# A change to a kernel

A Trainium2 kernel in raw Bass. Each change is traced through the code before it is run; then its result is given, and at the end why.

## The inputs

From the reference program:

~~~python
kernel_name = 'mk_metaformer_d1_conv_nhwc256_r4_3808c6'
~~~

The reference program's inputs, by name, type and shape:

~~~text
x: float32 [4, 32, 32, 64]
L0_conv_ln_g: float32 [64]
L0_conv_ln_b: float32 [64]
L0_conv_in_proj_w: float32 [256, 64]
L0_conv_conv_w: float32 [128, 4]
L0_conv_conv_b: float32 [128]
L0_conv_x_proj_w: float32 [36, 128]
L0_conv_dt_proj_w: float32 [128, 4]
L0_conv_dt_proj_b: float32 [128]
L0_conv_A_log: float32 [128, 16]
L0_conv_D: float32 [128]
L0_conv_out_proj_w: float32 [64, 128]
L0_conv_proj_w: float32 [64, 64]
L0_conv_proj_b: float32 [64]
L0_conv_skip_scale: float32 [1]
L0_ffn_gate_w: float32 [64, 8]
L0_ffn_gate_b: float32 [8]
L0_ffn_w1: float32 [8, 64, 256]
L0_ffn_b1: float32 [8, 256]
L0_ffn_w2: float32 [8, 256, 64]
L0_ffn_b2: float32 [8, 64]
~~~

## The kernel

This version passes the check below. Parts that the changes do not touch are left out, as marked.

~~~python
from contextlib import ExitStack
import concourse.bass as bass
from concourse import mybir
ALU = mybir.AluOpType
ACT = mybir.ActivationFunctionType
AX = mybir.AxisListType.X
F32 = mybir.dt.float32
BF16 = mybir.dt.bfloat16
I32 = mybir.dt.int32
P = 128
B, H, W, C = 4, 32, 32, 64
L = H * W
T = L // P
DI = 2 * C
N = 16
R = 4
TAPS = 4
HALF = 512
E, F = 8, 256
CAP = (B * L * 5 // 4 + E - 1) // E
ET = CAP // P
LN_C_EPS, LN_EPS = 1e-6, 1e-5
R_RES, R_PRB, R_ID, ROW = C, 2 * C, 2 * C + 1, 2 * C + 2
UNITS = [(b, 0, T) for b in range(B - 1)] + [(B - 1, 0, T // 2), (B - 1, T // 2, T // 2)]
V = len(UNITS)
CARRY = V - 2
NOWHERE = 1 << 20
BC_ALONE = 16
CSLOTS = 4
class Chain:
    def __init__(self, eng, sem, turn, steps):
        self.eng, self.sem, self.base, self.steps, self.n = eng, sem, turn * steps, steps, 0
    def __call__(self, ins):
        self.n += 1
        assert self.n <= self.steps
        ins.then_inc(self.sem, 1)
        self.eng.wait_ge(self.sem, self.base + self.n)
    def end(self):
        assert self.n == self.steps, (self.n, self.steps)
def metaformer_layer(nc, x, ln_g, ln_b, in_proj_w, conv_w, conv_b, x_proj_w, dt_proj_w, dt_proj_b, A_log,
# ... lines 41 to 43 left out
    out_dram = out_rows.rearrange("(b t p) c -> b p t c", b=B, p=P)
    slots_dram = nc.dram_tensor("slots", (E * CAP, ROW), F32, kind="Internal").ap()
    bc_rows = nc.dram_tensor("bc_rows", (B, 2 * N, L), F32, kind="Internal").ap()
    with ExitStack() as ctx:
        def sb(name, shape, dt=F32):
            return ctx.enter_context(nc.sbuf_tensor(name, shape, dt))
        def sem(name):
            return ctx.enter_context(nc.semaphore(name))
        Bp = ctx.enter_context(nc.psum_tensor("Bp", [P, L], F32))
        Cp = ctx.enter_context(nc.psum_tensor("Cp", [P, L], F32))
        Yp = ctx.enter_context(nc.psum_tensor("Yp", [P, L], F32))
        M0 = ctx.enter_context(nc.psum_tensor("M0", [P, HALF], F32))
        M1 = ctx.enter_context(nc.psum_tensor("M1", [P, HALF], F32))
        ident = sb("ident", [P, P])
# ... lines 58 to 61 left out
        ids = sb("ids", [P, B, T], I32)
# ... lines 63 to 92 left out
        w1s = sb("w1s", [P, E, F])
        w2s = sb("w2s", [P, E, 2, C])
        b1r = sb("b1r", [2 * E, P])
        b1c = sb("b1c", [P, 2 * E])
        b2s = sb("b2s", [P, E, C])
        tapA = sb("tapA", [P, P])
        tapB = sb("tapB", [P, P])
        wzT = sb("wzT", [C, P])
        bcT = sb("bcT", [P, 4, 2 * N])
# ... lines 102 to 105 left out
        PW = sb("PW", [C + 1, C])
# ... lines 107 to 109 left out
        delta = sb("delta", [P, L])
# ... lines 111 to 122 left out
        csb = sb("csb", [P, CSLOTS, L])
        bsb = sb("bsb", [P, CSLOTS, L])
        yt = sb("yt", [P, L])
        yt_free = yt
        bs = sb("bs", [P, 25, T])
        y2 = sb("y2", [P, T, C])
        sq = sb("sq", [P, T, C])
        cg = sb("cg", [P, T, C])
# ... lines 131 to 136 left out
        oh = sb("oh", [P, E, T], BF16)
        earlier = sb("earlier", [P, E, T], BF16)
        slot = sb("slot", [P, 2, T], I32)
        fill = sb("fill", [P, ROW])
        def within(buf, start, *dims):
            size = 1
            for d in dims:
                size *= d
            flat = buf[:, :, :].rearrange("p a l -> p (a l)")[:, start:start + size]
            names = "abcd"[:len(dims)]
            if len(dims) == 1:
                return flat
            return flat.rearrange(f"p ({' '.join(names)}) -> p {' '.join(names)}",
                                  **{k: d for k, d in zip(names[1:], dims[1:])})
# ... lines 151 to 156 left out
        xe = [rows4[:, i] for i in range(4)] + [rows3[:, i] for i in range(3)] + [rows1[:, 0]]
        xT = within(prod, 0, 2, CAP)
        h0 = within(prod, 2 * CAP, 2, CAP)
        h1 = within(prod, 4 * CAP, 2, CAP)
        ye = within(dA, 0, 4, ET, C)
        yo = within(dA, 4 * ET * C, 2, ET, C)
        fin = within(dA, 2 * L, ET, C).bitcast(I32)
        x_first, x_rest = sem("x_first"), sem("x_rest")
        w_first, w_in, late_in = sem("w_first"), sem("w_in"), sem("late_in")
        pool_const, pool_init = sem("pool_const"), sem("pool_init")
        taps_done = sem("taps_done")
# ... lines 168 to 176 left out
        s_mul, s_dA, s_scan, s_pP, s_sum, s_hl = map(sem, "s_mul s_dA s_scan s_pP s_sum s_hl".split())
        (b_yg, b_op, b_sq, b_y2, b_var, b_rs, b_n2, b_tr, b_n2T, b_pr, b_t1, b_tr3, b_h3T, b_lg, b_cg, b_var3, b_rs3,
         b_lgt, b_h3, b_ld, b_ex, b_oh, b_base, b_acc, b_pos, b_prb, b_ids, b_idx, b_dve, b_dve2, b_dve3, b_res,
         b_sent) = map(sem, (
             "b_yg b_op b_sq b_y2 b_var b_rs b_n2 b_tr b_n2T b_pr b_t1 b_tr3 b_h3T b_lg b_cg b_var3 b_rs3 "
             "b_lgt b_h3 b_ld b_ex b_oh b_base b_acc b_pos b_prb b_ids b_idx b_dve b_dve2 b_dve3 b_res b_sent").split())
        fill_done = sem("fill_done")
        e_in = [sem(f"e_in{e}") for e in range(E)]
        e_out = [sem(f"e_out{i}") for i in range(2)]
        e_zero, e_tr, e_xT, e_up, e_h0, e_h1, e_dn, e_y, e_yo, e_dve, e_diff = map(sem, (
            "e_zero e_tr e_xT e_up e_h0 e_h1 e_dn e_y e_yo e_dve e_diff").split())
        def at(buf, b):
            return buf[:, b % 2, :]
        def at_half(buf, b, q):
            return buf[:, b % 2, q * HALF:(q + 1) * HALF]
        def at_tiles(buf, b):
            return buf[:, bass.ds(b, 1), :, :].rearrange("p b t c -> p (b t) c")
        def over(col, n):
            return col.unsqueeze(2).broadcast_to([P, col.shape[1], n])
        def first(b):
            return isinstance(b, int) and b == 0
        def last(v):
            return v == V - 1
        def span(v):
            return slice(UNITS[v][1] * P, (UNITS[v][1] + UNITS[v][2]) * P)
        def halves(v):
            return [q for q in range(2) if UNITS[v][1] <= 4 * q < UNITS[v][1] + UNITS[v][2]]
        def quads(v):
            return sum(UNITS[i][2] // 4 for i in range(v))
        def sent(v):
            return 16 + 16 * sum(UNITS[i][2] for i in range(v))
        def rows(v):
            return rows_[:, v % 2]
        def work(i, nt):
            return M0[:, i * T * E:i * T * E + nt * E].rearrange("p (t e) -> p t e", e=E)
        def column(i, nt):
            return M0[:, 6 * T * E + i * T:6 * T * E + i * T + nt]
        def tiles(psum, n, k=T):
            return psum.rearrange("p (t c) -> p t c", t=k)[:, :, 0:n]
        HB = [slice(0, HALF), slice(HALF, L)]
# ... lines 217 to 226 left out
        def _(sp):
            sp.dma_start(xs_in[:, 0], x_dram[0]).then_inc(x_first, 16)
            for dst, src in ((wi[:, :, :], in_proj_w.rearrange("(h p) c -> p h c", p=P)), (cw[:, :], conv_w),
                             (gcol[:, :], ln_g.unsqueeze(1)), (bcol[:, :], ln_b.unsqueeze(1)),
                             (cb[:, :], conv_b.unsqueeze(1))):
                sp.dma_start(dst, src).then_inc(w_first, 16)
            for dst, src in ((dtb[:, :], dt_proj_b.unsqueeze(1)),
                             (xbc[:, :], x_proj_w[R:R + 2 * N, :]), (xdt[:, :], x_proj_w[0:R, :]),
                             (dtw[:, :], dt_proj_w), (alog[:, :], A_log), (Dcol[:, :], D.unsqueeze(1)),
                             (wo[:, :], out_proj_w), (pw[:, :], proj_w), (pb[:, :], proj_b.unsqueeze(0)),
                             (skcol[:, :], skip_scale.unsqueeze(0).broadcast_to([P, 1])),
                             (gw[:, :], gate_w), (gb[:, :], gate_b.unsqueeze(0).broadcast_to([P, E])),
                             (b1r[:, :], b1.rearrange("e (h f) -> (e h) f", h=2))):
                sp.dma_start(dst, src).then_inc(w_in, 16)
            sp.dma_start(xs_in[:, 1:B], x_dram[1:B].rearrange("b p t c -> p b t c")).then_inc(x_rest, 16)
            for dst, src in ((w1s[0:C, :, :], w1.rearrange("e c f -> c e f")),
                             (w2s[:, :, :, :], w2.rearrange("e (h f) c -> f e h c", h=2)),
                             (b2s[:, :, :], b2.unsqueeze(0).broadcast_to([P, E, C]))):
                sp.dma_start(dst, src).then_inc(late_in, 16)
            def store_rows(s):
                sp.wait_ge(f_row, 2 * s + 2)
                sp.dma_start(bc_rows[s], bcs[0:2 * N, s % 2, :]).then_inc(bc_stored, 16)
            def bring_B(v, n):
                k, b, c = N * v + n, UNITS[v][0], span(v)
                if k >= CSLOTS:
                    sp.wait_ge(s_mul, k - CSLOTS + 1)
                sp.dma_start(bsb[:, k % CSLOTS, c], bc_rows[b, n:n + 1, c].broadcast_to([P, c.stop - c.start])
                             ).then_inc(b_in[k % CSLOTS], 16)
            def bring_C(v, n):
                k, b, c = N * v + n, UNITS[v][0], span(v)
                if k >= CSLOTS:
                    sp.wait_ge(s_pP, k - CSLOTS + 1)
                sp.dma_start(csb[:, k % CSLOTS, c], bc_rows[b, N + n:N + n + 1, c].broadcast_to([P, c.stop - c.start])
                             ).then_inc(c_in[k % CSLOTS], 16)
            def store_residual(v):
                b, t0, nt = UNITS[v]
                sp.wait_ge(b_t1, v + 1)
                sp.dma_start(out_dram[b, :, t0:t0 + nt, :], rows(v)[:, 0:nt, R_RES:R_RES + C]).then_inc(b_res, 16)
            store_rows(0)
            for v in range(V):
                sp.wait_ge(bc_stored, 16 * (UNITS[v][0] + 1))
                bring_B(v, 0)
                bring_B(v, 1)
                for n in range(N):
                    bring_C(v, n)
                    if n + 2 < N:
                        bring_B(v, n + 2)
                    if n == 12 and v + 1 < B:
                        store_rows(v + 1)
                    if n == 11 and v:
                        store_residual(v - 1)
            store_residual(V - 1)
            sp.wait_ge(b_sent, sent(V))
            for e in range(E):
                sp.dma_start(xe[e], slots_dram[e * CAP:(e + 1) * CAP, :].rearrange("(k p) r -> p k r", p=P)
                             ).then_inc(e_in[e], 16)
        @block.gpsimd
        def _(pool):
            po = nc.gpsimd
            po.memset(ident[:, :], 0.0).then_inc(pool_init, 1)
            po.memset(tri[:, :], 1.0).then_inc(pool_init, 1)
            po.memset(ones[:, :], 1.0)
# ... lines 289 to 329 left out
            def scan(v, n):
                k, c = N * v + n, span(v)
                pool.wait_ge(c_in[k % CSLOTS], 16 * (k // CSLOTS + 1))
                pool.wait_ge(s_scan, k + 1)
                if k >= 4:
                    pool.wait_ge(s_sum, k - 3)
                po.tensor_tensor(prod[:, k % 4, c], h[:, k % 3, c], csb[:, k % CSLOTS, c], ALU.mult).then_inc(s_pP, 1)
            def front(f, n):
                if n == 13:
                    pool.wait_ge(f_ln, f + 1)
                    po.tensor_tensor(tabs[:, :], yt_free[:, :], tabs[:, :], ALU.subtract).then_inc(f_less, 1)
                    po.tensor_tensor(trel[:, :], trel[:, :], at(du, f), ALU.add).then_inc(f_high, 1)
            def back(v, n):
                b, t0, nt = UNITS[v]
                if n == 13:
                    if v:
                        m = UNITS[v - 1][2]
                        pool.wait_ge(b_pos, v)
                        po.tensor_tensor(earlier[:, :, 0:m], earlier[:, :, 0:m], oh[:, :, 0:m], ALU.add).then_inc(b_acc, 1)
                    if v >= 2:
                        pool.wait_ge(b_sent, sent(v - 1))
                    po.tensor_copy(rows(v)[:, 0:nt, R_ID:R_ID + 1].bitcast(I32),
                                   ids[:, b, t0:t0 + nt].unsqueeze(2)).then_inc(b_ids, 1)
            def scatter(v, t0, t1):
                if t0 == 0:
                    pool.wait_ge(b_sent, sent(v))
                pool.wait_ge(b_idx, v + 1)
                pool.wait_ge(b_h3, v + 1)
                pool.wait_ge(b_prb, v + 1)
                pool.wait_ge(b_ids, v + 1)
                for t in range(t0, t1):
                    po.indirect_dma_start(slots_dram[:, :], bass.IndirectOffsetOnAxis(ap=slot[:, v % 2, t:t + 1], axis=0),
                                          rows(v)[:, t, :], None, bounds_check=last_slot,
                                          oob_is_err=False).then_inc(b_sent, 16)
            last_slot = po.to_reg(E * CAP - 1)
            input_norm(0, 0, 1)
# ... lines 366 to 373 left out
                        front(v + 1, n)
                    scan(v, n)
            scatter(V - 2, 0, UNITS[V - 2][2])
            for n in range(16):
                back(V - 1, n)
            scatter(V - 1, 0, UNITS[V - 1][2])
            pool.wait_ge(b_res, 16 * V)
            for e in range(E):
                pool.wait_ge(e_yo, e + 1)
                for k in range(ET):
                    po.indirect_dma_start(out_rows, bass.IndirectOffsetOnAxis(
                        ap=xe[e][:, k, R_ID:R_ID + 1].bitcast(I32), axis=0), yo[:, e % 2, k, :], None,
                        bounds_check=B * L - 1, oob_is_err=False).then_inc(e_out[e % 2], 16)
            for i in range(2):
                pool.wait_ge(e_out[i], 16 * ET * len(range(i, E, 2)))
        @block.scalar
        def _(act):
            ac = nc.scalar
            def act_set():
                ac.preload_act_table_set("natural_log_exp_and_others")
            def front(f, n):
# ... lines 395 to 442 left out
                if first(f) and n in (10, 11):
                    act.wait_ge(f_dt, n - 9)
                    ac.activation(tabs[:, HB[n - 10]], bank(f, "step", n - 10), ACT.Abs,
                                  bias=dtb[:, :]).then_inc(f_abs, 1)
                if first(f) and n == 11:
                    act.drain()
                    ac.activation(at(du, f), tabs[:, :], ACT.Exp, scale=-1.0).then_inc(f_exp, 1)
                if first(f) and n == 12:
                    act.wait_ge(f_one, 1)
                    ac.activation(tabs[:, :], h[:, 0, :], ACT.Ln).then_inc(f_ln, 1)
                    ac.activation(te[:, :], at(du, f), ACT.Square, scale=0.5 ** 0.5)
                    ac.activation(small[:, :], at(du, f), ACT.Relu, scale=-255.0 * 1024.0,
                                  bias=edge[:, :]).then_inc(f_sq, 1)
                if not first(f) and n in (10, 11):
                    q = n - 10
                    act.wait_ge(f_dt, 2 * f + q + 1)
                    ac.activation(tabs[:, HB[q]], bank(f, "step", q), ACT.Abs, bias=dtb[:, :])
                    ac.activation(trel[:, HB[q]], bank(f, "step", q), ACT.Relu, bias=dtb[:, :]).then_inc(f_am, 1)
                if not first(f) and n == 11:
                    act.drain()
                    if f >= 2:
                        act.wait_ge(s_mul, 16 * (f - 1))
                    ac.activation(at(du, f), tabs[:, :], ACT.Exp, scale=-1.0)
                    act.drain()
# ... lines 467 to 474 left out
            def decay(v, n):
                k, c = N * v + n, span(v)
                if k >= 3:
                    act.wait_ge(s_scan, k - 2)
                ac.activation(dA[:, k % 3, c], delta[:, c], ACT.Exp, scale=aneg[:, n:n + 1]).then_inc(s_dA, 1)
            def carry(n):
                k = N * CARRY + n
                act.wait_ge(s_scan, k + 1)
                ac.activation(hl[:, n:n + 1], h[:, k % 3, HALF - 1:HALF], ACT.Copy).then_inc(s_hl, 1)
            def inverse_root(o, nt):
                ac.activation(bs[:, o + 1, 0:nt], bs[:, o, 0:nt], ACT.Ln, scale=1.0 / C, bias=eps5[:, 0:1])
                act.drain()
                return ac.activation(bs[:, o + 2, 0:nt], bs[:, o + 1, 0:nt], ACT.Exp, scale=-0.5)
            def back(v, n):
                nt = UNITS[v][2]
                if n == 2:
                    act.wait_ge(b_op, v + 1)
                    ac.activation(sq[:, 0:nt, :], tiles(M0[:, 0:nt * C], C, nt), ACT.Square).then_inc(b_sq, 1)
                    if not last(v):
                        ac.activation(y2[:, 0:nt, :], tiles(M0[:, 0:nt * C], C, nt), ACT.Copy).then_inc(b_y2, 1)
                if n == 3:
                    act.wait_ge(b_var, v + 1)
                    inverse_root(0, nt).then_inc(b_rs, 1)
                    if not last(v):
                        act.drain()
                        for t in range(nt):
                            ins = ac.activation(n2[:, t, 0:C], y2[:, t, :], ACT.Copy, scale=bs[:, 2, t:t + 1])
                        ins.then_inc(b_n2, 1)
                if n in (5, 6) and n - 5 < nt // 4:
                    q = n - 5
                    act.wait_ge(b_tr, quads(v) + q + 1)
                    ac.activation(bT[:, HB[q]], M1[0:C + 1, :], ACT.Copy).then_inc(b_n2T, 1)
                if n in (8, 9) and n - 8 < nt // 4:
                    q = n - 8
                    act.wait_ge(b_tr3, quads(v) + q + 1)
                    ac.activation(bT[0:C, HB[q]], M1[0:C, :], ACT.Copy).then_inc(b_h3T, 1)
                if n in (10, 11) and n - 10 < nt // 4:
                    q = n - 10
                    act.wait_ge(b_lg, quads(v) + q + 1)
                    src = tiles(M1[:, 0:4 * C], C, 4)
                    ac.activation(sq[:, 4 * q:4 * q + 4, :], src, ACT.Square)
                    ac.activation(cg[:, 4 * q:4 * q + 4, :], src, ACT.Copy).then_inc(b_cg, 1)
                if n == 13:
                    act.wait_ge(b_var3, v + 1)
                    inverse_root(10, nt).then_inc(b_rs3, 1)
                    if not last(v):
                        act.drain()
                        if v >= 2:
                            act.wait_ge(b_sent, sent(v - 1))
                        for t in range(nt):
                            ins = ac.activation(rows(v)[:, t, 0:C], cg[:, t, :], ACT.Copy, scale=bs[:, 12, t:t + 1])
                        ins.then_inc(b_h3, 1)
                if n == 15:
                    act.wait_ge(b_ld, v + 1)
                    ac.activation(lex[:, 0:nt, :], ld[:, 0:nt, :], ACT.Exp).then_inc(b_ex, 1)
                    act.wait_ge(b_oh, v + 1)
                    ac.activation(bs[:, 23, 0:nt], bs[:, 21, 0:nt], ACT.Copy, scale=-float(CAP),
                                  bias=float(E * CAP)).then_inc(b_base, 1)
            ac.preload_act_table(ACT.Silu)
            def input_norm(k, b0, b1):
                act.wait_ge(n_xm, k + 1)
                ac.activation(squares[:, b0 * T:b1 * T, :], fz[:, b0:b1].rearrange("p b t c -> p (b t) c"),
                              ACT.Square).then_inc(n_sq, 1)
# ... lines 538 to 560 left out
                        front(v + 1, n)
                    if v and n >= 8:
                        back(v - 1, n)
            for n in range(16):
                back(V - 1, n)
            def channels(e):
                act.wait_ge(e_tr, e + 1)
                if e >= 2:
                    act.wait_ge(e_up, 2 * (e - 1))
                ac.activation(xT[0:C, e % 2, :], Bp[0:C, 0:CAP], ACT.Copy).then_inc(e_xT, 1)
            channels(0)
            for e in range(E):
                act.wait_ge(e_up, 2 * e + 1)
                if e >= 2:
                    act.wait_ge(e_dn, e - 1)
                ac.activation(h0[:, e % 2, :], Cp[:, 0:CAP], ACT.Relu, bias=b1c[:, 2 * e:2 * e + 1]).then_inc(e_h0, 1)
                act.wait_ge(e_up, 2 * e + 2)
                ac.activation(h1[:, e % 2, :], Yp[:, 0:CAP], ACT.Relu,
                              bias=b1c[:, 2 * e + 1:2 * e + 2]).then_inc(e_h1, 1)
                if e + 1 < E:
                    channels(e + 1)
        @block.tensor
        def _(pe):
            te_ = nc.tensor
            idn = ident[:, :]
            def conv_weights():
                pe.wait_ge(w_first, 16 * 5)
                pe.wait_ge(pool_const, 1)
                te_.transpose(Cp[0:C, 256:384], wi[:, 1, :], idn)
                pe.wait_ge(taps_done, 1)
                te_.transpose(Cp[:, 0:128], taps[:, 0:2, :].rearrange("p k c -> p (k c)"), idn)
                te_.transpose(Cp[:, 128:256], taps[:, 2:4, :].rearrange("p k c -> p (k c)"), idn).then_inc(conv_tr, 1)
            def other_weights():
                te_.transpose(Bp[:, 384:416], xbc[:, :], ident[0:2 * N, 0:2 * N])
# ... lines 595 to 605 left out
            def front(f, n):
                if n == 0:
                    pe.wait_ge(n_z, 1 if first(f) else 2)
                    pe.wait_ge(f_row, 2 * f)
                    if f >= 2:
                        pe.wait_ge(f_am, 2 * f - 2)
                    if f >= 3:
                        pe.wait_ge(b_idx, f - 2)
                    for q in range(2):
                        for t in range(4):
                            ins = te_.transpose(bank(f, "norm", q)[0:C, t * P:(t + 1) * P], fz[:, f, 4 * q + t, :],
                                                idn)
                        ins.then_inc(f_tr, 1)
                if n in (2, 3):
                    q = n - 2
                    pe.wait_ge(f_top, 2 * f + q + 1)
                    if q == 1 and not (isinstance(f, int) and f <= 1):
                        pe.wait_ge(b_y2, f - 1)
                    if first(f):
                        pe.wait_ge(conv_ev, 1)
                    dst = bank(f, "conv", q)
                    te_.matmul(dst, tapA[:, :], xnT[:, f % 3, q * HALF:(q + 1) * HALF], start=True, stop=False)
                    te_.matmul(dst, tapB[:, :], xnT[:, f % 3, 2 + q * HALF:2 + (q + 1) * HALF], start=False,
                               stop=True).then_inc(f_mx, 1)
                if n in (4, 5):
                    q = n - 4
                    if not first(f):
                        pe.wait_ge((f_xcr, f_zr)[q], 2 * f - q)
                    te_.matmul(bank(f, "gate", q), wzT[:, :], xnT[0:C, f % 3, 3 + q * HALF:3 + (q + 1) * HALF], start=True,
                               stop=True).then_inc(f_mz, 1)
                if n in (8, 9) and not (first(f) and n == 9):
                    for q in ((0, 1) if first(f) else (n - 8,)):
                        if q == 0:
                            pe.wait_ge(f_silu, f + 1)
                            if not first(f):
                                pe.wait_ge(f_zr, 2 * f)
                        elif not first(f):
                            pe.wait_ge(f_row, 2 * f + 1)
                        te_.matmul(bank(f, "rows", q), bcT[:, :, :].rearrange("p k r -> p (k r)"), at_half(u, f, q),
                                   start=True, stop=True).then_inc(f_bc, 1)
                if n in (9, 10):
                    q = n - 9
                    if first(f):
                        pe.wait_ge(f_silu, f + 1)
                    else:
                        if q == 0:
                            pe.wait_ge(f_row, 2 * f + 2)
                        else:
                            pe.wait_ge(f_am, 2 * f - 1)
                    te_.matmul(bank(f, "step", q), wdt[:, :], at_half(u, f, q), start=True, stop=True).then_inc(f_dt, 1)
            def add_state(v, n):
                k, b = N * v + n, UNITS[v][0]
                if n == 0:
                    pe.wait_ge(b_yg, v)
                    pe.wait_ge(f_silu, b + 1)
                    for q in halves(v):
                        te_.matmul(Yp[:, HB[q]], diagD[:, :], at_half(u, b, q), start=True, stop=False,
                                   skip_group_check=True)
                pe.wait_ge(s_pP, k + 1)
                for q in halves(v):
                    ins = te_.matmul(Yp[:, HB[q]], idn, prod[:, k % 4, HB[q]], start=False, stop=(n == 15),
                                     skip_group_check=True)
                ins.then_inc(s_sum, 1)
# ... lines 669 to 757 left out
                        back(v - 1, n)
                    if n:
                        add_state(v, n - 1)
            add_state(V - 1, 15)
            for n in range(16):
                back(V - 1, n)
            def turn(e):
                pe.wait_ge(e_in[e], 16)
                if e:
                    pe.wait_ge(e_xT, e)
                for k in range(ET):
                    ins = te_.transpose(Bp[0:C, k * P:(k + 1) * P], xe[e][:, k, 0:C], idn)
                ins.then_inc(e_tr, 1)
            def up(e):
                pe.wait_ge(e_xT, e + 1)
                for k, dst in enumerate((Cp, Yp)):
                    if e:
                        pe.wait_ge((e_h0, e_h1)[k], e)
                    for c in (slice(0, HALF), slice(HALF, CAP)):
                        ins = te_.matmul(dst[:, c], w1s[:, e, k * P:(k + 1) * P], xT[:, e % 2, c], start=True,
                                         stop=True)
                    ins.then_inc(e_up, 1)
            def down(e):
                pe.wait_ge(e_h0, e + 1)
                pe.wait_ge(e_h1, e + 1)
                if e >= 2:
                    pe.wait_ge(e_y, e - 1)
                for k in range(ET):
                    for i, hid in enumerate((h0, h1)):
                        ins = te_.matmul((M0, M1)[e % 2][:, k * C:(k + 1) * C], hid[:, e % 2, k * P:(k + 1) * P],
                                         w2s[:, e, i, :], start=(i == 0), stop=(i == 1))
                ins.then_inc(e_dn, 1)
            pe.wait_ge(b_idx, V)
            for k in range(12):
                te_.matmul(Yp[:, HB[k % 2]], idn, delta[:, HB[k % 2]], start=True, stop=True)
            pe.wait_ge(e_zero, 1)
            turn(0)
            up(0)
            turn(1)
            down(0)
            up(1)
            for e in range(1, E):
                if e + 1 < E:
                    turn(e + 1)
                if e + 1 < E:
                    up(e + 1)
                down(e)
        @block.vector
        def _(dve):
            ve = nc.vector
            X = mybir.AxisListType.X
            def input_sum(k, c):
                dve.wait_ge((x_first, x_rest)[k], 16)
                ve.reduce_sum(fs[:, 0, c], xs_in[:, :, :, :].rearrange("p b t c -> p (b t) c")[:, c, :],
                              X).then_inc(n_sum, 1)
            def input_squares(k, c):
                dve.wait_ge(n_sq, k + 1)
                ve.reduce_sum(fs[:, 2, c], squares[:, c, :], X).then_inc(n_var, 1)
            def front(f, n):
                if n == 14:
                    if first(f):
                        dve.wait_ge(f_ln, 1)
                        ve.tensor_tensor(tabs[:, :], h[:, 1, :], tabs[:, :], ALU.subtract).then_inc(f_less, 1)
                    dve.wait_ge(f_less, f + 1)
                    dve.wait_ge(f_sq, f + 1)
                    ve.copy_predicated(tabs[:, :], small[:, :], te[:, :]).then_inc(f_pick, 1)
                if n == 15:
                    dve.wait_ge(f_pick, f + 1)
                    dve.wait_ge(f_high, f + 1)
                    if not first(f):
                        dve.wait_ge(s_dA, 16 * f)
                    ve.tensor_tensor(delta[:, :], trel[:, :], tabs[:, :], ALU.subtract).then_inc(f_delta, 1)
                    dve.wait_ge(f_delta, f + 1)
                    ve.tensor_tensor(Cp[:, :], delta[:, :], at(u, f), ALU.mult).then_inc(f_du, 1)
# ... lines 832 to 845 left out
            def scan(v, n):
                k, c = N * v + n, span(v)
                whole = UNITS[v][2] == T
                if k >= 3:
                    dve.wait_ge(s_pP, k - 2)
                if N * CARRY <= k - 3 < N * (CARRY + 1):
                    dve.wait_ge(s_hl, k - 3 - N * CARRY + 1)
                if v == CARRY + 1:
                    dve.wait_ge(s_hl, n + 1)
                dve.wait_ge(s_mul, k + 1)
                dve.wait_ge(s_dA, k + 1)
                ve.tensor_tensor_scan(h[:, k % 3, c], dA[:, k % 3, c], Bp[:, :] if whole else Bp[:, HB[n % 2]],
                                      hl[:, n:n + 1] if v == CARRY + 1 else 0.0, ALU.mult, ALU.add).then_inc(s_scan, 1)
                if n + 1 < 16 and whole:
                    drive(v, n + 1)
                if n + 1 < 16 and not whole and n % 2:
                    drive_pair(v, n + 1)
            def back(v, n):
# ... lines 864 to 886 left out
                if n == 13:
# ... lines 888 to 894 left out
                    ve.tensor_tensor(work(3, nt), work(2, nt), over(bs[:, 20, 0:nt], E), ALU.is_equal)
                    ve.tensor_tensor(ld[:, 0:nt, :], work(2, nt), over(bs[:, 20, 0:nt], E), ALU.subtract).then_inc(b_ld, 1)
                if n == 14:
                    link = Chain(dve, b_dve2, v, 2)
# ... lines 899 to 904 left out
                    ve.tensor_tensor(oh[:, :, 0:nt].rearrange("p e t -> p t e"), work(4, nt),
                                     over(bs[:, 21, 0:nt], E), ALU.is_equal).then_inc(b_oh, 1)
                    if last(v):
                        ve.tensor_tensor(rows(v)[:, 0:nt, 0:C], cg[:, 0:nt, :], over(bs[:, 12, 0:nt], C),
                                         ALU.mult).then_inc(b_h3, 1)
                if n == 15:
                    link = Chain(dve, b_dve3, v, 5)
                    dve.wait_ge(b_ex, v + 1)
                    link(ve.reduce_sum(bs[:, 22, 0:nt], lex[:, 0:nt, :], X))
                    ve.reciprocal(rows(v)[:, 0:nt, R_PRB:R_PRB + 1], bs[:, 22, 0:nt].unsqueeze(2)).then_inc(b_prb, 1)
                    dve.wait_ge(b_pos, v + 1)
                    link(ve.tensor_tensor(work(5, nt), M1[:, T * E:2 * T * E].rearrange("p (e t) -> p t e", e=E)[:, 0:nt],
                                          oh[:, :, 0:nt].rearrange("p e t -> p t e"), ALU.mult))
                    link(ve.reduce_sum(column(0, nt), work(5, nt), X))
                    link(ve.tensor_scalar(bs[:, 24, 0:nt], column(0, nt), float(CAP), float(2 * E * CAP), ALU.is_ge, ALU.mult))
                    dve.wait_ge(b_base, v + 1)
                    link(ve.tensor_tensor(column(1, nt), column(0, nt), bs[:, 23, 0:nt], ALU.add))
                    link.end()
                    ve.tensor_tensor(slot[:, v % 2, 0:nt], column(1, nt), bs[:, 24, 0:nt], ALU.add).then_inc(b_idx, 1)
            one, rest_of_x = slice(0, T), slice(T, B * T)
            ve.memset(w1s[C:P, :, :], 0.0)
            input_sum(0, one)
            dve.wait_ge(w_first, 16 * 5)
            for k in range(TAPS):
# ... lines 929 to 980 left out
                        front(v + 1, n)
            for n in range(16):
                back(V - 1, n)
            ve.memset(xT[C:P, :, :], 0.0).then_inc(e_zero, 1)
            dve.wait_ge(late_in, 16 * 3)
            for e in range(E):
                link = Chain(dve, e_dve, e, 4)
                y, cl, ok, diff = (ye[:, i] for i in range(4))
                dve.wait_ge(e_dn, e + 1)
                ve.tensor_tensor(y, tiles((M0, M1)[e % 2][:, 0:ET * C], C, ET),
                                 b2s[:, e, :].unsqueeze(1).broadcast_to([P, ET, C]), ALU.add).then_inc(e_y, 1)
                dve.wait_ge(e_y, e + 1)
                link(ve.tensor_tensor(y, y, xe[e][:, :, R_PRB:R_PRB + 1].broadcast_to([P, ET, C]), ALU.mult))
                ve.tensor_tensor(diff, y, y, ALU.subtract).then_inc(e_diff, 1)
                ve.tensor_scalar(cl, y, 1e4, -1e4, ALU.min, ALU.max)
                link(ve.tensor_tensor(ok, y, y, ALU.is_equal))
# ... lines 997 to 1000 left out
                if e >= 2:
                    dve.wait_ge(e_out[e % 2], 16 * ET * (e // 2))
                ve.tensor_tensor(yo[:, e % 2], cl, xe[e][:, :, R_RES:R_RES + C], ALU.add).then_inc(e_yo, 1)
                link.end()
_INS = ['x', 'L0_conv_ln_g', 'L0_conv_ln_b', 'L0_conv_in_proj_w', 'L0_conv_conv_w', 'L0_conv_conv_b',
        'L0_conv_x_proj_w', 'L0_conv_dt_proj_w', 'L0_conv_dt_proj_b', 'L0_conv_A_log', 'L0_conv_D',
        'L0_conv_out_proj_w', 'L0_conv_proj_w', 'L0_conv_proj_b', 'L0_conv_skip_scale', 'L0_ffn_gate_w',
        'L0_ffn_gate_b', 'L0_ffn_w1', 'L0_ffn_b1', 'L0_ffn_w2', 'L0_ffn_b2']
_OUTS = [((4, 32, 32, 64), 'float32')]
def kernel(**inputs):
# ... lines 1011 to 1016 left out
    for name in _INS:
        a = _np.ascontiguousarray(inputs[name])
        arrays[f"in_{name}_dram"] = a
        args.append(nc.dram_tensor(f"in_{name}_dram", a.shape, _mybir.dt.from_np(a.dtype), kind="ExternalInput").ap())
    for i, (shape, dtype) in enumerate(_OUTS):
        dt = _mybir.dt.from_np(_np.dtype(dtype))
        args.append(nc.dram_tensor(f"out_{i}_dram", shape, dt, kind="ExternalOutput").ap())
# ... lines 1024 to 1028 left out
~~~

## The check

Each version is built for the chip and then run in the instruction-level simulator with its race detector on. The run must end, and the outputs must be finite and agree with the reference within bounds. A version can fail by a data race, a semaphore race, a deadlock, NaN or inf, wrong values, a read of memory that it has not written, or a refusal by the build. The simulator fills memory that was never written with NaN and refuses most reads of bytes that still belong to an earlier tile.

## Change 1, to the kernel above

~~~diff
--- before.py
+++ after.py
@@ -20,6 +20,10 @@
 CAP = (B * L * 5 // 4 + E - 1) // E
 ET = CAP // P
 LN_C_EPS, LN_EPS = 1e-6, 1e-5
+HX = C + E
+CHUNKS = [(e, k0, k1) for e in range(E) for k0, k1 in ((0, 3), (3, ET))]
+BLOCKS = 2 * E
+BAR = 2.0 ** 100
 R_RES, R_PRB, R_ID, ROW = C, 2 * C, 2 * C + 1, 2 * C + 2
 UNITS = [(b, 0, T) for b in range(B - 1)] + [(B - 1, 0, T // 2), (B - 1, T // 2, T // 2)]
 V = len(UNITS)
@@ -95,6 +99,7 @@
         b1r = sb("b1r", [2 * E, P])
         b1c = sb("b1c", [P, 2 * E])
         b2s = sb("b2s", [P, E, C])
+        b2z = sb("b2z", [P, C])
         tapA = sb("tapA", [P, P])
         tapB = sb("tapB", [P, P])
         wzT = sb("wzT", [C, P])
@@ -137,6 +142,8 @@
         oh = sb("oh", [P, E, T], BF16)
         earlier = sb("earlier", [P, E, T], BF16)
         slot = sb("slot", [P, 2, T], I32)
+        hx = sb("hx", [P, T // 2, HX])
+        hxT = sb("hxT", [P, HALF])
         fill = sb("fill", [P, ROW])
         def within(buf, start, *dims):
             size = 1
@@ -161,6 +168,10 @@
         ye = within(dA, 0, 4, ET, C)
         yo = within(dA, 4 * ET * C, 2, ET, C)
         fin = within(dA, 2 * L, ET, C).bitcast(I32)
+        hid = within(csb, 2 * L, 2, HALF)
+        dy = within(bsb, L, 4, T // 2, C)
+        dout = within(bsb, 2 * L, T // 2, C)
+        dfin = within(bsb, 2 * L + HALF, T // 2, C).bitcast(I32)
         x_first, x_rest = sem("x_first"), sem("x_rest")
         w_first, w_in, late_in = sem("w_first"), sem("w_in"), sem("late_in")
         pool_const, pool_init = sem("pool_const"), sem("pool_init")
@@ -180,7 +191,9 @@
          b_sent) = map(sem, (
              "b_yg b_op b_sq b_y2 b_var b_rs b_n2 b_tr b_n2T b_pr b_t1 b_tr3 b_h3T b_lg b_cg b_var3 b_rs3 "
              "b_lgt b_h3 b_ld b_ex b_oh b_base b_acc b_pos b_prb b_ids b_idx b_dve b_dve2 b_dve3 b_res b_sent").split())
-        fill_done = sem("fill_done")
+        fill_done, w1_zero, bars = sem("fill_done"), sem("w1_zero"), sem("bars")
+        b_hx, d_tr, d_xT, d_up, d_hid, d_dn, d_dve, d_diff, d_fin, d_out = map(
+            sem, "b_hx d_tr d_xT d_up d_hid d_dn d_dve d_diff d_fin d_out".split())
         e_in = [sem(f"e_in{e}") for e in range(E)]
         e_out = [sem(f"e_out{i}") for i in range(2)]
         e_zero, e_tr, e_xT, e_up, e_h0, e_h1, e_dn, e_y, e_yo, e_dve, e_diff = map(sem, (
@@ -241,7 +254,7 @@
             sp.dma_start(xs_in[:, 1:B], x_dram[1:B].rearrange("b p t c -> p b t c")).then_inc(x_rest, 16)
             for dst, src in ((w1s[0:C, :, :], w1.rearrange("e c f -> c e f")),
                              (w2s[:, :, :, :], w2.rearrange("e (h f) c -> f e h c", h=2)),
-                             (b2s[:, :, :], b2.unsqueeze(0).broadcast_to([P, E, C]))):
+                             (b2s[:, :, :], b2.unsqueeze(0).broadcast_to([P, E, C])), (b2z[C:HX, :], b2)):
                 sp.dma_start(dst, src).then_inc(late_in, 16)
             def store_rows(s):
                 sp.wait_ge(f_row, 2 * s + 2)
@@ -275,11 +288,16 @@
                         store_rows(v + 1)
                     if n == 11 and v:
                         store_residual(v - 1)
-            store_residual(V - 1)
-            sp.wait_ge(b_sent, sent(V))
+            sp.wait_ge(s_pP, N * V)
+            sp.wait_ge(s_mul, N * V)
+            sp.wait_ge(b_sent, sent(V - 1))
             for e in range(E):
                 sp.dma_start(xe[e], slots_dram[e * CAP:(e + 1) * CAP, :].rearrange("(k p) r -> p k r", p=P)
                              ).then_inc(e_in[e], 16)
+            sp.wait_ge(d_fin, 1)
+            b, t0, nt = UNITS[V - 1]
+            sp.dma_start(out_dram[b, :, t0:t0 + nt, :], dout[:, :, :]).then_inc(d_out, 16)
+            sp.wait_ge(d_out, 16)
         @block.gpsimd
         def _(pool):
             po = nc.gpsimd
@@ -348,8 +366,9 @@
                         po.tensor_tensor(earlier[:, :, 0:m], earlier[:, :, 0:m], oh[:, :, 0:m], ALU.add).then_inc(b_acc, 1)
                     if v >= 2:
                         pool.wait_ge(b_sent, sent(v - 1))
-                    po.tensor_copy(rows(v)[:, 0:nt, R_ID:R_ID + 1].bitcast(I32),
-                                   ids[:, b, t0:t0 + nt].unsqueeze(2)).then_inc(b_ids, 1)
+                    if not last(v):
+                        po.tensor_copy(rows(v)[:, 0:nt, R_ID:R_ID + 1].bitcast(I32),
+                                       ids[:, b, t0:t0 + nt].unsqueeze(2)).then_inc(b_ids, 1)
             def scatter(v, t0, t1):
                 if t0 == 0:
                     pool.wait_ge(b_sent, sent(v))
@@ -374,10 +393,12 @@
                         front(v + 1, n)
                     scan(v, n)
             scatter(V - 2, 0, UNITS[V - 2][2])
+            pool.wait_ge(s_sum, N * V)
+            po.memset(xT[C:P, :, :], 0.0).then_inc(e_zero, 1)
+            pool.wait_ge(e_zero, 1)
             for n in range(16):
                 back(V - 1, n)
-            scatter(V - 1, 0, UNITS[V - 1][2])
-            pool.wait_ge(b_res, 16 * V)
+            pool.wait_ge(b_res, 16 * (V - 1))
             for e in range(E):
                 pool.wait_ge(e_yo, e + 1)
                 for k in range(ET):
@@ -453,6 +474,11 @@
                     ac.activation(te[:, :], at(du, f), ACT.Square, scale=0.5 ** 0.5)
                     ac.activation(small[:, :], at(du, f), ACT.Relu, scale=-255.0 * 1024.0,
                                   bias=edge[:, :]).then_inc(f_sq, 1)
+                if f == 1 and n == 2:
+                    act.wait_ge(w1_zero, 1)
+                    act.wait_ge(pool_const, 1)
+                    ac.activation(w1s[C:HX, :, :], ident[C:HX, C:HX].unsqueeze(2).broadcast_to([E, E, F]), ACT.Copy,
+                                  scale=BAR, bias=-BAR).then_inc(bars, 1)
                 if not first(f) and n in (10, 11):
                     q = n - 10
                     act.wait_ge(f_dt, 2 * f + q + 1)
@@ -527,6 +553,8 @@
                 if n == 15:
                     act.wait_ge(b_ld, v + 1)
                     ac.activation(lex[:, 0:nt, :], ld[:, 0:nt, :], ACT.Exp).then_inc(b_ex, 1)
+                    if last(v):
+                        return
                     act.wait_ge(b_oh, v + 1)
                     ac.activation(bs[:, 23, 0:nt], bs[:, 21, 0:nt], ACT.Copy, scale=-float(CAP),
                                   bias=float(E * CAP)).then_inc(b_base, 1)
@@ -561,24 +589,43 @@
                         front(v + 1, n)
                     if v and n >= 8:
                         back(v - 1, n)
-            for n in range(16):
-                back(V - 1, n)
-            def channels(e):
-                act.wait_ge(e_tr, e + 1)
+            def channels(i):
+                e, k0, k1 = CHUNKS[i]
+                act.wait_ge(e_tr, i + 1)
                 if e >= 2:
-                    act.wait_ge(e_up, 2 * (e - 1))
-                ac.activation(xT[0:C, e % 2, :], Bp[0:C, 0:CAP], ACT.Copy).then_inc(e_xT, 1)
-            channels(0)
-            for e in range(E):
-                act.wait_ge(e_up, 2 * e + 1)
+                    act.wait_ge(e_up, 2 * (i - 3))
+                ac.activation(xT[0:C, e % 2, k0 * P:k1 * P], Bp[0:C, 0:(k1 - k0) * P], ACT.Copy).then_inc(e_xT, 1)
+            def hidden(i):
+                e, k0, k1 = CHUNKS[i]
+                c, w = slice(k0 * P, k1 * P), (k1 - k0) * P
+                act.wait_ge(e_up, 2 * i + 1)
                 if e >= 2:
                     act.wait_ge(e_dn, e - 1)
-                ac.activation(h0[:, e % 2, :], Cp[:, 0:CAP], ACT.Relu, bias=b1c[:, 2 * e:2 * e + 1]).then_inc(e_h0, 1)
-                act.wait_ge(e_up, 2 * e + 2)
-                ac.activation(h1[:, e % 2, :], Yp[:, 0:CAP], ACT.Relu,
+                ac.activation(h0[:, e % 2, c], Cp[:, 0:w], ACT.Relu, bias=b1c[:, 2 * e:2 * e + 1]).then_inc(e_h0, 1)
+                act.wait_ge(e_up, 2 * i + 2)
+                ac.activation(h1[:, e % 2, c], Cp[:, HALF:HALF + w], ACT.Relu,
                               bias=b1c[:, 2 * e + 1:2 * e + 2]).then_inc(e_h1, 1)
-                if e + 1 < E:
-                    channels(e + 1)
+            def dense_hidden(j):
+                act.wait_ge(d_up, j + 1)
+                if j >= 2:
+                    act.wait_ge(d_dn, j - 1)
+                ac.activation(hid[:, j % 2, :], Yp[:, HB[j % 2]], ACT.Relu, bias=b1c[:, j:j + 1]).then_inc(d_hid, 1)
+            for n in range(14):
+                back(V - 1, n)
+            channels(0)
+            for i in range(len(CHUNKS)):
+                if i + 1 < len(CHUNKS):
+                    channels(i + 1)
+                hidden(i)
+                if i == 2:
+                    back(V - 1, 15)
+                if i == 3:
+                    act.wait_ge(d_tr, 1)
+                    ac.activation(hxT[0:HX, :], Yp[0:HX, HB[1]], ACT.Copy).then_inc(d_xT, 1)
+                if i >= 4:
+                    dense_hidden(i - 4)
+            for j in range(len(CHUNKS) - 4, BLOCKS):
+                dense_hidden(j)
         @block.tensor
         def _(pe):
             te_ = nc.tensor
@@ -758,50 +805,88 @@
                         back(v - 1, n)
                     if n:
                         add_state(v, n - 1)
-            add_state(V - 1, 15)
-            for n in range(16):
-                back(V - 1, n)
-            def turn(e):
+            def turn(i):
+                e, k0, k1 = CHUNKS[i]
                 pe.wait_ge(e_in[e], 16)
+                if i:
+                    pe.wait_ge(e_xT, i)
+                else:
+                    pe.wait_ge(s_scan, N * V)
+                for k in range(k0, k1):
+                    ins = te_.transpose(Bp[0:C, (k - k0) * P:(k - k0 + 1) * P], xe[e][:, k, 0:C], idn)
+                ins.then_inc(e_tr, 1)
+            def up(i):
+                e, k0, k1 = CHUNKS[i]
+                pe.wait_ge(e_xT, i + 1)
+                for k in range(2):
+                    if i:
+                        pe.wait_ge((e_h0, e_h1)[k], i)
+                    else:
+                        pe.wait_ge(s_mul, N * V)
+                    te_.matmul(Cp[:, k * HALF:k * HALF + (k1 - k0) * P], w1s[:, e, k * P:(k + 1) * P],
+                               xT[:, e % 2, k0 * P:k1 * P], start=True, stop=True).then_inc(e_up, 1)
+            def down(e):
+                pe.wait_ge(e_h0, 2 * e + 2)
+                pe.wait_ge(e_h1, 2 * e + 2)
                 if e:
-                    pe.wait_ge(e_xT, e)
+                    pe.wait_ge(e_y, e)
                 for k in range(ET):
-                    ins = te_.transpose(Bp[0:C, k * P:(k + 1) * P], xe[e][:, k, 0:C], idn)
-                ins.then_inc(e_tr, 1)
-            def up(e):
-                pe.wait_ge(e_xT, e + 1)
-                for k, dst in enumerate((Cp, Yp)):
-                    if e:
-                        pe.wait_ge((e_h0, e_h1)[k], e)
-                    for c in (slice(0, HALF), slice(HALF, CAP)):
-                        ins = te_.matmul(dst[:, c], w1s[:, e, k * P:(k + 1) * P], xT[:, e % 2, c], start=True,
-                                         stop=True)
-                    ins.then_inc(e_up, 1)
-            def down(e):
-                pe.wait_ge(e_h0, e + 1)
-                pe.wait_ge(e_h1, e + 1)
-                if e >= 2:
-                    pe.wait_ge(e_y, e - 1)
-                for k in range(ET):
-                    for i, hid in enumerate((h0, h1)):
-                        ins = te_.matmul((M0, M1)[e % 2][:, k * C:(k + 1) * C], hid[:, e % 2, k * P:(k + 1) * P],
+                    for i, part in enumerate((h0, h1)):
+                        ins = te_.matmul(Bp[:, HALF + k * C:HALF + (k + 1) * C], part[:, e % 2, k * P:(k + 1) * P],
                                          w2s[:, e, i, :], start=(i == 0), stop=(i == 1))
                 ins.then_inc(e_dn, 1)
-            pe.wait_ge(b_idx, V)
-            for k in range(12):
-                te_.matmul(Yp[:, HB[k % 2]], idn, delta[:, HB[k % 2]], start=True, stop=True)
+            def dense_turn():
+                pe.wait_ge(b_hx, 1)
+                pe.wait_ge(b_yg, V)
+                for t in range(T // 2):
+                    ins = te_.transpose(Yp[0:HX, HALF + t * P:HALF + (t + 1) * P], hx[:, t, :], idn)
+                ins.then_inc(d_tr, 1)
+            def dense_up(j):
+                e, part = j // 2, j % 2
+                if j < 2:
+                    pe.wait_ge(d_xT, 1)
+                else:
+                    pe.wait_ge(d_hid, j - 1)
+                te_.matmul(Yp[:, HB[j % 2]], w1s[0:HX, e, part * P:(part + 1) * P], hxT[0:HX, :], start=True,
+                           stop=True).then_inc(d_up, 1)
+            def dense_down(j):
+                e, part = j // 2, j % 2
+                if j == 0:
+                    pe.wait_ge(b_idx, V)
+                    for t in range(T // 2):
+                        te_.matmul(M0[:, t * C:(t + 1) * C], hxT[0:HX, t * P:(t + 1) * P], b2z[0:HX, :], start=(t == 0),
+                                   stop=False, skip_group_check=True)
+                pe.wait_ge(d_hid, j + 1)
+                for t in range(T // 2):
+                    ins = te_.matmul(M0[:, t * C:(t + 1) * C], hid[:, j % 2, t * P:(t + 1) * P], w2s[:, e, part, :],
+                                     start=False, stop=(j == BLOCKS - 1 and t == T // 2 - 1), skip_group_check=True)
+                ins.then_inc(d_dn, 1)
+            add_state(V - 1, 15)
+            for n in range(13):
+                back(V - 1, n)
             pe.wait_ge(e_zero, 1)
+            pe.wait_ge(late_in, 16 * 4)
+            pe.wait_ge(bars, 1)
             turn(0)
-            up(0)
-            turn(1)
-            down(0)
-            up(1)
-            for e in range(1, E):
-                if e + 1 < E:
-                    turn(e + 1)
-                if e + 1 < E:
-                    up(e + 1)
-                down(e)
+            for i in range(len(CHUNKS)):
+                if i + 1 < len(CHUNKS):
+                    turn(i + 1)
+                up(i)
+                if i == 2:
+                    back(V - 1, 15)
+                if i == 3:
+                    dense_turn()
+                if i >= 4:
+                    dense_up(i - 4)
+                if i >= 2 and i % 2 == 0:
+                    down(i // 2 - 1)
+                if i >= 5:
+                    dense_down(i - 5)
+            down(E - 1)
+            for j in range(len(CHUNKS) - 4, BLOCKS):
+                dense_up(j)
+                dense_down(j - 1)
+            dense_down(BLOCKS - 1)
         @block.vector
         def _(dve):
             ve = nc.vector
@@ -905,24 +990,33 @@
                     ve.tensor_tensor(oh[:, :, 0:nt].rearrange("p e t -> p t e"), work(4, nt),
                                      over(bs[:, 21, 0:nt], E), ALU.is_equal).then_inc(b_oh, 1)
                     if last(v):
-                        ve.tensor_tensor(rows(v)[:, 0:nt, 0:C], cg[:, 0:nt, :], over(bs[:, 12, 0:nt], C),
-                                         ALU.mult).then_inc(b_h3, 1)
+                        ve.tensor_tensor(hx[:, :, C:HX], work(4, nt), over(bs[:, 21, 0:nt], E), ALU.is_equal)
+                        ve.tensor_tensor(hx[:, :, 0:C], cg[:, 0:nt, :], over(bs[:, 12, 0:nt], C),
+                                         ALU.mult).then_inc(b_hx, 1)
                 if n == 15:
                     link = Chain(dve, b_dve3, v, 5)
                     dve.wait_ge(b_ex, v + 1)
                     link(ve.reduce_sum(bs[:, 22, 0:nt], lex[:, 0:nt, :], X))
-                    ve.reciprocal(rows(v)[:, 0:nt, R_PRB:R_PRB + 1], bs[:, 22, 0:nt].unsqueeze(2)).then_inc(b_prb, 1)
+                    if last(v):
+                        ve.reciprocal(bs[:, 19, 0:nt], bs[:, 22, 0:nt])
+                    else:
+                        ve.reciprocal(rows(v)[:, 0:nt, R_PRB:R_PRB + 1], bs[:, 22, 0:nt].unsqueeze(2)).then_inc(b_prb, 1)
                     dve.wait_ge(b_pos, v + 1)
                     link(ve.tensor_tensor(work(5, nt), M1[:, T * E:2 * T * E].rearrange("p (e t) -> p t e", e=E)[:, 0:nt],
                                           oh[:, :, 0:nt].rearrange("p e t -> p t e"), ALU.mult))
                     link(ve.reduce_sum(column(0, nt), work(5, nt), X))
+                    if last(v):
+                        link(ve.tensor_scalar(bs[:, 24, 0:nt], column(0, nt), float(CAP), None, ALU.is_lt))
+                        ve.tensor_tensor(bs[:, 23, 0:nt], bs[:, 24, 0:nt], bs[:, 19, 0:nt], ALU.mult).then_inc(b_idx, 1)
+                        return
                     link(ve.tensor_scalar(bs[:, 24, 0:nt], column(0, nt), float(CAP), float(2 * E * CAP), ALU.is_ge, ALU.mult))
                     dve.wait_ge(b_base, v + 1)
                     link(ve.tensor_tensor(column(1, nt), column(0, nt), bs[:, 23, 0:nt], ALU.add))
                     link.end()
                     ve.tensor_tensor(slot[:, v % 2, 0:nt], column(1, nt), bs[:, 24, 0:nt], ALU.add).then_inc(b_idx, 1)
             one, rest_of_x = slice(0, T), slice(T, B * T)
-            ve.memset(w1s[C:P, :, :], 0.0)
+            ve.memset(w1s[C:P, :, :], 0.0).then_inc(w1_zero, 1)
+            ve.memset(b2z[0:C, :], 0.0)
             input_sum(0, one)
             dve.wait_ge(w_first, 16 * 5)
             for k in range(TAPS):
@@ -981,13 +1075,12 @@
                         front(v + 1, n)
             for n in range(16):
                 back(V - 1, n)
-            ve.memset(xT[C:P, :, :], 0.0).then_inc(e_zero, 1)
-            dve.wait_ge(late_in, 16 * 3)
+            dve.wait_ge(late_in, 16 * 4)
             for e in range(E):
                 link = Chain(dve, e_dve, e, 4)
                 y, cl, ok, diff = (ye[:, i] for i in range(4))
                 dve.wait_ge(e_dn, e + 1)
-                ve.tensor_tensor(y, tiles((M0, M1)[e % 2][:, 0:ET * C], C, ET),
+                ve.tensor_tensor(y, tiles(Bp[:, HALF:HALF + ET * C], C, ET),
                                  b2s[:, e, :].unsqueeze(1).broadcast_to([P, ET, C]), ALU.add).then_inc(e_y, 1)
                 dve.wait_ge(e_y, e + 1)
                 link(ve.tensor_tensor(y, y, xe[e][:, :, R_PRB:R_PRB + 1].broadcast_to([P, ET, C]), ALU.mult))
@@ -1002,6 +1095,21 @@
                     dve.wait_ge(e_out[e % 2], 16 * ET * (e // 2))
                 ve.tensor_tensor(yo[:, e % 2], cl, xe[e][:, :, R_RES:R_RES + C], ALU.add).then_inc(e_yo, 1)
                 link.end()
+            link = Chain(dve, d_dve, 0, 4)
+            y, cl, ok, diff = (dy[:, i] for i in range(4))
+            nt = T // 2
+            dve.wait_ge(d_dn, BLOCKS)
+            dve.wait_ge(b_idx, V)
+            link(ve.tensor_tensor(y, tiles(M0[:, 0:nt * C], C, nt), over(bs[:, 23, 0:nt], C), ALU.mult))
+            ve.tensor_tensor(diff, y, y, ALU.subtract).then_inc(d_diff, 1)
+            ve.tensor_scalar(cl, y, 1e4, -1e4, ALU.min, ALU.max)
+            link(ve.tensor_tensor(ok, y, y, ALU.is_equal))
+            dve.wait_ge(d_diff, 1)
+            ve.tensor_scalar(dfin[:, :, :], diff, 0.0, None, ALU.is_equal)
+            link(ve.tensor_tensor(cl, cl, ok, ALU.mult))
+            link(ve.copy_predicated(cl, dfin[:, :, :], y))
+            ve.tensor_tensor(dout[:, :, :], cl, rows(V - 1)[:, 0:nt, R_RES:R_RES + C], ALU.add).then_inc(d_fin, 1)
+            link.end()
 _INS = ['x', 'L0_conv_ln_g', 'L0_conv_ln_b', 'L0_conv_in_proj_w', 'L0_conv_conv_w', 'L0_conv_conv_b',
         'L0_conv_x_proj_w', 'L0_conv_dt_proj_w', 'L0_conv_dt_proj_b', 'L0_conv_A_log', 'L0_conv_D',
         'L0_conv_out_proj_w', 'L0_conv_proj_w', 'L0_conv_proj_b', 'L0_conv_skip_scale', 'L0_ffn_gate_w',
~~~

### Trace

1. Hunks in order.
- Constants: HX=72; CHUNKS has 16 entries (3 then 2 tiles per expert); BLOCKS=16; BAR=2^100.
- SBUF: `b2z`, `hx` and `hxT` add 256+1152+2048 bytes per partition. `hid` views csb[2048:3072], `dy` bsb[1024:2048], `dout` bsb[2048:2304], `dfin` bsb[2560:2816].
- Semaphores: `w1_zero`, `bars`, `b_hx` and the `d_*` group.
- SP: a fourth `late_in` DMA; last residual store removed; `xe` loads wait on s_pP, s_mul and sent(V-1); a direct store of the last unit.
- Pool: no id copy or scatter for the last unit; it now clears xT.
- ACT: bars written into w1s; chunked `channels`/`hidden`; `dense_hidden`.
- PE: chunked turn/up, `down` into Bp bank 1, the dense path in Yp and M0; warm-up matmuls gone.
- DVE: last unit fills hx and a gate in bs[23]; dense epilogue.

2. `late_in` and SP. Four DMAs give 64, and the printed waits on PE and DVE both ask `16 * 4`. Any other wait on it would be in left-out lines and is not judged. CAP=(5120+7)//8=640, ET=5. sent(4)=16+16*(8+8+8+4)=464, exactly the fill plus the scatters of units 0 to 3; the last unit no longer scatters, so the threshold is reachable and complete.

3. Do the `xe` loads overwrite live bytes? The rows4/rows3/rows1 lines are left out. The loads wait for `s_pP` 80 (all readers of h and csb) and `s_mul` 80 (the bsb reuse guard). Sizes are 2600, 1950 and 650 words; whether they meet `hid` (from word 2048) or `dy` (from 1024) cannot be told from the printed lines. No printed line shows an overlap.

4. xT clearing on Pool. `pool.wait_ge(s_sum, N * V)` requires 80, raised by PE's `add_state(V - 1, 15)`, which PE issues before `back(V - 1, n)`. So prod has been read. Pool waits before its own back(V-1,13); could PE be waiting for that earlier? b_acc is given by Pool there, but PE passes add_state first, so s_sum does not depend on it. PE waits `e_zero` before turn(0), so ACT's later writes into xT, h0 and h1 follow too.

5. Bars. DVE clears w1s[64:128] and raises w1_zero; ACT waits for that and for pool_const, then writes partitions 64 to 71. ident's diagonal gives 2^100-2^100=0, all else -2^100. Sparse `up` reads all 128 rows, but xT[64:128] is 0, so the product is 0 and finite. In the dense path the one-hot row adds 0 for the chosen expert and -2^100 otherwise; Relu yields 0. PE waits `bars`. The call site of ACT's front(1,2) is partly left out; the printed `front(v + 1, n)` reaches it.

6. Chunk pipeline, first trips. PE: turn(0) waits e_in[0] and s_scan 80 (Bp's last scan reads); i=0: turn(1) waits e_xT 1, up(0) waits e_xT 1 and s_mul 80. ACT: channels(0), channels(1), hidden(0). Cp bank k is rewritten only after e_h0/e_h1 reach i. Widths 384 and 256 fit a bank.
Middle trip i=4, e=2: channels(4) waits e_up 2, i.e. up(0), the old reader of xT[0][0:384]. hidden(4) waits e_dn 1; down(0) was issued in PE's i=2 trip after hidden(1). Closed.
Last trip: i=14 issues down(6), the tail down(7). It waits e_h0 16, reached by hidden(15). e_xT ends at 16.

7. Bank conflicts. Transposes use Bp bank 0 (at most 384 columns), read by ACT; `down` uses Bp columns 512 to 831, bank 1, read by DVE. `pe.wait_ge(e_y, e)` makes each down follow the earlier DVE read. The Trainium skill says different banks do not collide. Before down(0), s_scan 80 had ended scan reads.

8. Back of the last unit is split. PE runs n<13, then 15 at i=2; ACT runs n<14, then 15 at i=2. The printed ACT back has no n==14. PE's back is left out, so an n of 13 or 14 there cannot be examined. Is there a cycle? DVE's back 15 waits b_ex (ACT, i=2) and b_pos (PE, i=2). PE's i=2 needs turn(3) with e_xT 3 from channels(2) in ACT's i=1, and up(2) with hidden(1); neither needs DVE's expert loop. b_ld comes from DVE n=13, fed by earlier stages. Pool's back(V-1,13) waits b_pos V-1, from the earlier unit. No cycle. ACT returns before b_base, and DVE returns before its b_base wait, so they match.

9. Gate. Chain turns for b_dve3 start at 20; four links run before `return`, and the skipped `end()` only drops an assertion, with no later unit. bs[19] is written by reciprocal and read after three waited links on the same FIFO engine. bs[24] is waited by its link. Position below CAP keeps the probability, otherwise 0: dropped tokens keep their residual. Any earlier uses of bs[19] would be in left-out lines.

10. Dense input. hx gets 64 normalised channels and 8 one-hot columns; `b_hx` sits on the second write, and VectorE is FIFO. dense_turn waits b_hx and `b_yg` V, then fills Yp bank 1 with 4*128 columns over 72 partitions. ACT copies to hxT at i=3 and raises d_xT.

11. Dense loop. dense_up(0) writes Yp bank 0, dense_up(1) bank 1, both after d_xT; j>=2 waits d_hid j-1, the read of the same bank. dense_hidden(j) waits d_dn j-1, freeing hid[j%2]. At PE i=5: dense_up(1), dense_down(0), the latter waiting d_hid 1 from ACT's i=4. The loop covers dense_up 0 to 11 and dense_down 0 to 10; the tail covers 12 to 15 and 11 to 15. ACT's tail matches. b1c column j = 2e+part.

12. M0 accumulation. b_idx V precedes the first write, so DVE's work columns are finished. Only t=0 of the b2z matmuls has start; by the Trainium skill it clears the whole bank's bits, so t=1..3 overwrite their disjoint columns and set bits, and all later matmuls add. A second start would lose sums; there is none. b2z[0:64] is zeroed, [64:72] holds b2; hxT's one-hot selects one row. DVE's b2z memset is early and followed by DVE increments PE waits on.

13. Dense epilogue. d_dn 16 precedes the M0 read. Links: y, ok, cl*ok, copy_predicated = 4, equal to the chain's steps. The first link ends y before its readers; the `ok` link also covers cl; dfin precedes the third link. dout is ready at d_fin, before SP's store. Writers of rows(4) residuals are in left-out back lines; b_sent and the slot v%2=0 leave no later writer.

14. Output overlap. SP stores unit 4's rows without ordering against Pool's last scatters, those of experts 6 and 7. Those scatters carry ids from units 0 to 3 only, since unit 4 never entered slots; empty slots presumably hold NOWHERE (fill is left out), skipped by bounds. Addresses are disjoint. A detector that took the whole destination would object, but the experts' scatters already overlap each other on that view. The residual stores still counted are 4, matching `16 * (V - 1)`.

15. Weighing. No printed line produces a failure. The riskiest access is dense_down's shared M0 bank, closed by `start=(t == 0)` after `pe.wait_ge(b_idx, V)`. Remaining doubts are the hidden overlays of xe, PE's unseen back steps and the unordered output store. The forecast is a pass.

Verdict before the run: it passes the check (chance of passing: 75 in 100).

### Result

The version passed the check. It also gave the right result on a Trainium2 chip.

## Why change 1 passed

A near version failed with a data race:

~~~text
RaceCondition: Serialization hazard (Pool instruction with Q7 core 0 writing SBUF partitions 64-79 then Pool instruction with Q7 core 4 writing SBUF partitions 64-79): the earlier instruction is Pool instruction #161 and engine Pool is only synchronized with Pool instructions through #156 when the current instruction issues; two Q7 cores both reading, or both writing, the same 16 SBUF partitions at the same time can corrupt data and hang the Pool engine (seen on trn2 hardware). Make the Pool engine wait for the earlier instruction's completion before it issues the current one.
Earlier instruction:
[cut]
~~~

From that version to this one:

~~~diff
--- before.py
+++ after.py
@@ -396,4 +396,5 @@
             pool.wait_ge(s_sum, N * V)
             po.memset(xT[C:P, :, :], 0.0).then_inc(e_zero, 1)
+            pool.wait_ge(e_zero, 1)
             for n in range(16):
                 back(V - 1, n)
~~~

The place that could most easily have broken is the clearing of `xT[C:P, :, :]`, which this change puts on Pool. Its operand starts at partition 64, so Q7 core 0 writes partitions 64-79. The next printed Pool compute instruction is in `back(V - 1, 13)`: the `earlier[:, :, 0:m]` add, which covers all 128 partitions from start 0, so core 4 writes 64-79.

The Trainium skill's GPSIMD page says that consecutive Pool instructions are no barrier between the cores. `pool.wait_ge(b_pos, v)` before the add follows another engine's progress and says nothing of the memset. `pool.wait_ge(e_zero, 1)`, placed directly after the memset, makes Pool wait for its completion.

The near version lacked only that line. Its message reports core 0, then core 4, writing 64-79, with Pool synchronized only through #156 when #161 was the earlier instruction. The memset is likely #161 and the `earlier` add likely the later one; the message as printed names neither. The rule that two cores must not write the same 16 partitions at once comes from the message. On the other side, `pool.wait_ge(s_sum, N * V)` orders the last `scan` before the memset.

The trace in hindsight. The forecast was right, but the trace did not close the risk that the near version shows. Step 4 checked the xT clearing only against PE and ACT; it never compared the memset with its Pool neighbour or mentioned `pool.wait_ge(e_zero, 1)`. Step 15 then named M0 as riskiest.

Step 3 is false in "all readers of h and csb": ACT's `carry` also reads h. The threshold still follows it, because the last unit's scans wait `s_hl` up to 16.

Steps 3, 8, 9, 13 and 14 left points on unprinted lines. The pass settles the `xe` overlays, PE's unseen back steps and the unordered output store for this checked run; the chip gave the right result too.

To carry over. When a compute instruction whose operand starts at a partition other than 0 is moved to Pool, map its Q7 cores from that start and check that Pool waits for its completion before the next Pool instruction that reaches the same 16 partitions with another core in the same direction (both reading, or both writing).
